# Dispatch phase: loop re-indexed by round and quad, with the waits and offsets of every engine's step rewritten

A Trainium2 kernel in raw Bass, reviewed for correctness before it was run.

## The reference

~~~python
import numpy as np
import jax
import jax.numpy as jnp
def _softmax(x, axis=-1):
    return jax.nn.softmax(x, axis=axis)
def _gelu(x):
    return jax.nn.gelu(x, approximate=True)
def _silu(x):
    return jax.nn.silu(x)
def _sigmoid(x):
    return jax.nn.sigmoid(x)
def _layernorm(x, axis=-1, eps=1e-05):
    m = jnp.mean(x, axis=axis, keepdims=True)
    v = jnp.var(x, axis=axis, keepdims=True)
    return (x - m) / jnp.sqrt(v + eps)
def _scatter_add(tgt, idx, src, axis=0):
    return tgt.at[idx].add(src)
def _segment_sum(src, seg, n):
    return jax.ops.segment_sum(src, seg, n)
kernel_name = 'mk_seq_preln_d1_jaxref_r8_9fd931'
def setup_inputs(seed: int=0):
    np.random.seed(seed)
    _w = jnp.asarray
    def _L0_attn_setup():
        import jax, jax.numpy as jnp
        import numpy as np
        N_EMBD = 128
        N_HEAD = 16
        HEAD_DIM = N_EMBD // N_HEAD
        KV_RANK = 32
        Q_RANK = 64
        ROPE_DIM = 32
        B, T = (2, 256)
        EPS = 1e-06
        def _rope_tables(T, dim):
            inv_freq = 1.0 / 10000.0 ** (np.arange(0, dim, 2, dtype=np.float32) / dim)
            t = np.arange(T, dtype=np.float32)
            freqs = np.outer(t, inv_freq)
            emb = np.concatenate([freqs, freqs], -1)
            return (jnp.asarray(np.cos(emb)), jnp.asarray(np.sin(emb)))
        def _apply_rope(x, cos, sin):
            d2 = x.shape[-1] // 2
            x1, x2 = (x[..., :d2], x[..., d2:])
            rot = jnp.concatenate([-x2, x1], axis=-1)
            return x * cos[None, None, :, :] + rot * sin[None, None, :, :]
        key = jax.random.key(seed)
        ks = jax.random.split(key, 10)
        def w(k, fan_in, fan_out):
            return jax.random.normal(k, (fan_in, fan_out), dtype=jnp.float32) * fan_in ** (-0.5)
        return {'x': jax.random.normal(ks[0], (B, T, N_EMBD), dtype=jnp.float32), 'W_kv': w(ks[1], N_EMBD, KV_RANK), 'g_kv': jnp.ones((KV_RANK,), dtype=jnp.float32), 'W_kdec': w(ks[2], KV_RANK, N_HEAD * HEAD_DIM), 'W_vdec': w(ks[3], KV_RANK, N_HEAD * HEAD_DIM), 'W_q': w(ks[4], N_EMBD, Q_RANK), 'W_qdec': w(ks[5], Q_RANK, N_HEAD * HEAD_DIM), 'W_krope': w(ks[6], N_EMBD, N_HEAD * ROPE_DIM), 'W_qrope': w(ks[7], Q_RANK, N_HEAD * ROPE_DIM), 'W_o': w(ks[8], N_HEAD * HEAD_DIM, N_EMBD)}
    _L0_attn_in = _L0_attn_setup()
    def _L0_ffn_setup():
        import jax, jax.numpy as jnp
        import numpy as np
        T, Z, D_DIM = (8, 256, 128)
        N_EXP, P_SLOT, H = (64, 32, 128)
        LN_EPS = 1e-05
        key = jax.random.key(seed)
        k = jax.random.split(key, 5)
        s = 0.02
        return {'x': jax.random.normal(k[0], (T, Z, D_DIM), dtype=jnp.float32), 'phi_w': jax.random.normal(k[1], (N_EXP * P_SLOT, D_DIM), dtype=jnp.float32) * s, 'phi_b': jax.random.normal(k[2], (N_EXP * P_SLOT,), dtype=jnp.float32) * s, 'expert_w': jax.random.normal(k[3], (N_EXP, D_DIM, H), dtype=jnp.float32) * s, 'expert_b': jax.random.normal(k[4], (N_EXP, H), dtype=jnp.float32) * s}
    _L0_ffn_in = _L0_ffn_setup()
    _d = {'L0_attn_x': _L0_attn_in['x'], 'L0_attn_W_kv': _L0_attn_in['W_kv'], 'L0_attn_g_kv': _L0_attn_in['g_kv'], 'L0_attn_W_kdec': _L0_attn_in['W_kdec'], 'L0_attn_W_vdec': _L0_attn_in['W_vdec'], 'L0_attn_W_q': _L0_attn_in['W_q'], 'L0_attn_W_qdec': _L0_attn_in['W_qdec'], 'L0_attn_W_krope': _L0_attn_in['W_krope'], 'L0_attn_W_qrope': _L0_attn_in['W_qrope'], 'L0_attn_W_o': _L0_attn_in['W_o'], 'L0_ffn_phi_w': _L0_ffn_in['phi_w'], 'L0_ffn_phi_b': _L0_ffn_in['phi_b'], 'L0_ffn_expert_w': _L0_ffn_in['expert_w'], 'L0_ffn_expert_b': _L0_ffn_in['expert_b']}
    _x0 = _d['L0_attn_x']
    _d['L0_attn_x'] = jax.random.normal(jax.random.fold_in(jax.random.key(seed), 1), (16, 256, 128), dtype=_x0.dtype)
    del _x0
    return _d
def reference(L0_attn_x, L0_attn_W_kv, L0_attn_g_kv, L0_attn_W_kdec, L0_attn_W_vdec, L0_attn_W_q, L0_attn_W_qdec, L0_attn_W_krope, L0_attn_W_qrope, L0_attn_W_o, L0_ffn_phi_w, L0_ffn_phi_b, L0_ffn_expert_w, L0_ffn_expert_b):
    def _L0_attn_ref(x, W_kv, g_kv, W_kdec, W_vdec, W_q, W_qdec, W_krope, W_qrope, W_o):
        import jax, jax.numpy as jnp
        import numpy as np
        N_EMBD = 128
        N_HEAD = 16
        HEAD_DIM = N_EMBD // N_HEAD
        KV_RANK = 32
        Q_RANK = 64
        ROPE_DIM = 32
        B, T = (2, 256)
        EPS = 1e-06
        def _rope_tables(T, dim):
            inv_freq = 1.0 / 10000.0 ** (np.arange(0, dim, 2, dtype=np.float32) / dim)
            t = np.arange(T, dtype=np.float32)
            freqs = np.outer(t, inv_freq)
            emb = np.concatenate([freqs, freqs], -1)
            return (jnp.asarray(np.cos(emb)), jnp.asarray(np.sin(emb)))
        def _apply_rope(x, cos, sin):
            d2 = x.shape[-1] // 2
            x1, x2 = (x[..., :d2], x[..., d2:])
            rot = jnp.concatenate([-x2, x1], axis=-1)
            return x * cos[None, None, :, :] + rot * sin[None, None, :, :]
        Bx, Tx, C = x.shape
        kv_c = x @ W_kv
        kv_c = kv_c * jax.lax.rsqrt(jnp.mean(kv_c * kv_c, axis=-1, keepdims=True) + EPS) * g_kv
        q_c = x @ W_q
        def heads(y, d):
            return y.reshape(Bx, Tx, N_HEAD, d).transpose(0, 2, 1, 3)
        k_content = heads(kv_c @ W_kdec, HEAD_DIM)
        v = heads(kv_c @ W_vdec, HEAD_DIM)
        q_content = heads(q_c @ W_qdec, HEAD_DIM)
        k_rope = heads(x @ W_krope, ROPE_DIM)
        q_rope = heads(q_c @ W_qrope, ROPE_DIM)
        cos, sin = _rope_tables(Tx, ROPE_DIM)
        q_rope = _apply_rope(q_rope, cos, sin)
        k_rope = _apply_rope(k_rope, cos, sin)
        q = jnp.concatenate([q_content, q_rope], axis=-1)
        k = jnp.concatenate([k_content, k_rope], axis=-1)
        scale = 1.0 / jnp.sqrt(jnp.float32(q.shape[-1]))
        scores = jnp.einsum('bhqd,bhkd->bhqk', q, k) * scale
        causal = jnp.tril(jnp.ones((Tx, Tx), dtype=bool))
        scores = jnp.where(causal[None, None], scores, jnp.float32(-jnp.inf))
        attn = jax.nn.softmax(scores, axis=-1)
        out = jnp.einsum('bhqk,bhkd->bhqd', attn, v)
        out = out.transpose(0, 2, 1, 3).reshape(Bx, Tx, N_HEAD * HEAD_DIM)
        return out @ W_o
    def _L0_ffn_ref(x, phi_w, phi_b, expert_w, expert_b):
        import jax, jax.numpy as jnp
        import numpy as np
        T, Z, D_DIM = (8, 256, 128)
        N_EXP, P_SLOT, H = (64, 32, 128)
        LN_EPS = 1e-05
        t, z, d = x.shape
        n = expert_w.shape[0]
        p = phi_w.shape[0] // n
        logits = (jnp.einsum('tzd,ed->tze', x, phi_w) + phi_b).reshape(t, z, n, p)
        D = jax.nn.softmax(logits, axis=3)
        C = jax.nn.softmax(logits, axis=2)
        X_tilde = jnp.einsum('tznp,tzd->npd', D, x)
        X_tilde = jnp.clip(X_tilde, -33000.0, 65000.0)
        mu = jnp.mean(X_tilde, axis=-1, keepdims=True)
        var = jnp.mean(jnp.square(X_tilde - mu), axis=-1, keepdims=True)
        X_tilde = (X_tilde - mu) * jax.lax.rsqrt(var + LN_EPS)
        X_tilde = jnp.tanh(X_tilde)
        Y_tilde = jnp.einsum('npd,ndH->npH', X_tilde, expert_w) + expert_b[:, None, :]
        Y = jnp.einsum('tznp,npH->tzH', C, Y_tilde)
        return Y
    x = L0_attn_x
    x = x + _L0_attn_ref(_layernorm(x, axis=-1), L0_attn_W_kv, L0_attn_g_kv, L0_attn_W_kdec, L0_attn_W_vdec, L0_attn_W_q, L0_attn_W_qdec, L0_attn_W_krope, L0_attn_W_qrope, L0_attn_W_o)
    x = x + _L0_ffn_ref(_layernorm(x, axis=-1), L0_ffn_phi_w, L0_ffn_phi_b, L0_ffn_expert_w, L0_ffn_expert_b)
    return x
_drawn_inputs = setup_inputs
def setup_inputs(seed=0):
    import zlib
    import numpy as np
    out = dict(_drawn_inputs(seed))
    spreads = {'L0_attn_g_kv': (1.0, 0.2)}
    factors = {'L0_ffn_phi_b': 38.371}
    for name, (base, spread) in spreads.items():
        noise = np.random.default_rng([zlib.crc32(name.encode()), seed]).standard_normal(out[name].shape)
        drawn = base * np.exp(spread * noise) if base else spread * noise
        out[name] = jnp.asarray(drawn.astype(out[name].dtype))
    for name, factor in factors.items():
        out[name] = (out[name] * factor).astype(out[name].dtype)
    return out
~~~

## The kernel before

This version passed the check below.

Parts that the change does not touch are left out, as marked.

~~~python
import concourse.bass as bass
from concourse import mybir
from contextlib import ExitStack
F32 = mybir.dt.float32
F32R = mybir.dt.float32r
BF16 = mybir.dt.bfloat16
F16 = mybir.dt.float16
ALU = mybir.AluOpType
ACT = mybir.ActivationFunctionType
AX = mybir.AxisListType
BATCH, T, D = 16, 256, 128
HEADS, HD, ROPE = 16, 8, 32
QR, KVR = 64, 32
SCALE = float(HD + ROPE) ** -0.5
GROUPS, PER = 4, 4
EXPERTS, SLOTS = 64, 32
NS = EXPERTS * SLOTS
HALF, HALF_E = NS // 2, EXPERTS // 2
TILES = BATCH * T // 128
LN_EPS, RMS_EPS = 1e-5, 1e-6
CLIP_LOW, CLIP_HIGH = -33000.0, 65000.0
UNITS = 9
STACKED = 16 * 30
PLACES = [{(0, 1): 0, (0, 0): 1, (1, 1): 2}, {(0, 0): 0, (1, 1): 1, (0, 1): 2}]
CHUNK = 512
STEPS = BATCH * T // CHUNK
NCH = NS // 128
def wait(eng, sem, value):
    if isinstance(value, int) and value <= 0:
        return
    eng.wait_ge(sem, value)
class Chain:
    def __init__(self, eng, sem):
        self.eng, self.sem, self.per, self.n, self.base = eng, sem, None, 0, 0
    def start(self, turn):
        if self.per is None and self.n:
            self.per = self.n
        self.base, self.n = (turn * self.per if self.per else 0), 0
    def link(self, ins):
        self.n += 1
        ins.then_inc(self.sem, 1)
        self.eng.wait_ge(self.sem, self.base + self.n)
def settle(eng, passed):
    eng.sem_inc(passed, 1)
def layernorm(dve, passed, link, src, stats, moments, var, rstd, var_ready, rstd_ready, turn, dst):
    for i in range(2):
        ins = dve.bn_stats(stats[:, i, :], src[:, i, :])
# ... lines 48 to 51 left out
    link(ins)
    dve.tensor_scalar(var[:, :], moments[:, :, 1], LN_EPS, None, ALU.add).then_inc(var_ready, 1)
    wait(dve, rstd_ready, turn)
    for i in range(2):
        ins = dve.tensor_scalar(dst[:, i, :], src[:, i, :], moments[:, i, 0:1], rstd[:, i:i + 1],
                                ALU.subtract, ALU.mult)
    return ins
def layer_kernel(nc, x, w_qkv, w_k, w_q, w_kcv, w_qc, g_kv, w_o, phi_t, phi_b, exp_w, exp_b,
                 c_ident, c_rope, c_mask, c_ones, c_same, c_dshift, c_cshift, c_expert,
                 content_d, max_d, out):
    with ExitStack() as stack:
        def sb(name, shape, dt=F32):
            return stack.enter_context(nc.sbuf_tensor(name, shape, dt))
# ... lines 65 to 78 left out
def attention(nc, x, w_qkv, w_k, w_q, w_kcv, w_qc, g_kv, w_o, c_ident, c_rope, c_mask,
              c_ones, content_d, max_d, x2, xn2, xT2h, xT2l, ident):
    with ExitStack() as stack:
        def sb(name, shape, dt=F32):
            return stack.enter_context(nc.sbuf_tensor(name, shape, dt))
        def pb(name, shape, dt=F32):
            return stack.enter_context(nc.psum_tensor(name, shape, dt))
        def sem(name):
            return stack.enter_context(nc.semaphore(name))
# ... lines 88 to 162 left out
        LOADS = 19
        def steps(eng, step):
            step(-1, 1, False, False, True)
            step(0, 0, False, True, True)
# ... lines 167 to 175 left out
        with nc.Block() as block:
# ... lines 177 to 241 left out
            def _(pool):
# ... lines 243 to 249 left out
                def step(pair, par, prev, cur, nxt):
                    k = 2 * pair + par
                    def inverse_root(src, ready, dst, done, turn):
                        wait(pool, ready, turn)
                        pool.tensor_tensor(dst[:, :], src[:, :], power[:, :],
                                           ALU.pow).then_inc(done, 1)
# ... lines 256 to 486 left out
            def _(pe):
# ... lines 488 to 491 left out
                def step(pair, par, prev, cur, nxt):
                    k = 2 * pair + par
                    def project(n):
# ... lines 495 to 499 left out
                        for a in range(2):
# ... lines 501 to 506 left out
                            elif a == 0:
                                passes = ((wqch[:, :], q), (wqcl[:, :], q))
                            else:
                                passes = ((wkcv[:, 0, :], kv),)
                            for i, (w, m) in enumerate(passes):
# ... lines 512 to 514 left out
                    def keys_by_queries(u):
                        if u < 2:
                            wait(pe, max_read, 8 * k - 1 + u)
                        else:
                            wait(pe, exp_done, 8 * (k - 1) + u - 1)
                        for e, h in enumerate(unit_heads(u)):
                            bank = score[:, 2 * (u % 2) + e, :]
                            for i, j in ((0, 0), (0, 1), (1, 1)):
                                at = 128 * PLACES[e][i, j]
                                ins = pe.matmul(bank[:, at:at + 128],
                                                ks[1 - par][:, h, 128 * i:128 * i + 128],
                                                qs[1 - par][:, h, 128 * j:128 * j + 128],
                                                start=True, stop=True)
                        ins.then_inc(st_done, 1)
                    def queries_by_keys(u):
                        if u < 2:
                            wait(pe, exp_done, 8 * k - 1 + u)
                        else:
                            wait(pe, max_read, 8 * k + u - 1)
                        for e, h in enumerate(unit_heads(u)):
                            bank = score[:, 2 * (u % 2) + e, :]
                            pe.matmul(bank[:, 0:256], identb[:, :],
                                      mask[:, :, :].rearrange("p a t -> p (a t)"), start=True,
                                      stop=False, skip_group_check=True)
                            for i, j, at in ((0, 0, 0), (1, 1, 128), (1, 0, 256)):
                                ins = pe.matmul(bank[:, at:at + 128],
                                                qs[par][0:120, h, 128 * i:128 * i + 128],
                                                ks[par][0:120, h, 128 * j:128 * j + 128],
                                                start=False, stop=True, skip_group_check=True)
                        ins.then_inc(rows_done, 1)
                    def weigh(g):
                        wait(pe, masked, 8 * (k - 1) + 2 * g + 2)
                        for i, q in ((0, 0), (0, 1), (1, 1)):
                            for den in range(2):
                                for j in range(GROUPS):
                                    h = PER * j + g
                                    w = ones[:, g, :] if den else \
                                        vp[:, 1 - par, i, 32 * h:32 * h + 32]
                                    at = 128 * PLACES[j % 2][i, q]
                                    to = T * den + 128 * q
                                    ins = pe.matmul(
                                        acc[32 * j:32 * j + 32, to:to + 128], w,
                                        pt[:, g % 2, j, at:at + 128],
                                        start=(g == 0 and i == q == den == 0),
                                        stop=(g == 3 and i == q), skip_group_check=True)
                        ins.then_inc(pv_done, 1)
                    if cur:
# ... lines 562 to 649 left out
def dispatch(nc, phi_t, phi_b, exp_w, exp_b, c_dshift, c_expert, xn2, xT2h, xT2l, ident, phT_h,
             phT_l, mcT, yt):
    with ExitStack() as stack:
        def sb(name, shape, dt=F32):
            return stack.enter_context(nc.sbuf_tensor(name, shape, dt))
        def pb(name, shape, dt=F32):
            return stack.enter_context(nc.psum_tensor(name, shape, dt))
        def sem(name):
            return stack.enter_context(nc.semaphore(name))
# ... lines 659 to 673 left out
        mdT = sb("mdT", [3 * HALF_E, 2, 128], F32R)
        mc = sb("mc", [128, TILES, SLOTS])
        mc2, mcm, resc = sb("mc2", [128, SLOTS]), sb("mcm", [128, 2, SLOTS]), sb("resc", [128, SLOTS])
        mcp = sb("mcp", [128, 3, SLOTS], BF16)
# ... lines 678 to 688 left out
        loaded, ew_in, filled, cast, setup_done = (sem("d_loaded"), sem("ew_in"), sem("d_filled"),
                                                   sem("d_cast"), sem("d_setup"))
        d_in = [sem(f"d_in{i}") for i in range(4)]
        xd_in = [sem(f"xd_in{i}") for i in range(4)]
        b_in, bpart_ready, bias_in = sem("b_in"), sem("bpart_ready"), sem("bias_in")
        lg_done, md_ready, mc_read, md_ps, mdT_ready = (sem("lg_done"), sem("md_ready"),
                                                        sem("mc_read"), sem("md_ps"),
                                                        sem("mdT_ready"))
        mcm_ready, passed = sem("mcm_ready"), sem("d_passed")
        mcp_ready, mc_ps, mcT_ready = sem("mcp_ready"), sem("mc_ps"), sem("mcT_ready")
        shifted, exp_done, den_ready, scaled, summed = (sem("shifted"), sem("d_exp"),
                                                        sem("den_ready"), sem("scaled"),
                                                        sem("summed"))
        xs_ready = sem("xs_ready")
        c_set, c_md, c_mc, c_den, c_ex = (sem("d_chain_setup"), sem("d_chain_md"),
                                          sem("d_chain_mc"), sem("d_chain_den"),
                                          sem("d_chain_ex"))
        sv_ready, sr_ready = sem("sv_ready"), sem("sr_ready")
        x_ps, sx_ready, th_ready, th_ps, thT_ready, y_ps, y_ready = (
            sem("x_ps"), sem("sx_ready"), sem("th_ready"), sem("th_ps"), sem("thT_ready"),
            sem("d_y_ps"), sem("d_y_ready"))
        def steps(eng, step):
            def at(quad, r):
                return [None if not 0 <= 4 * quad + r - lag < 2 * TILES else
                        int(4 * quad + r - lag >= TILES) for lag in (0, 1, 3)]
            for half in range(2):
                for r in range(4):
                    step(half * TILES // 4, r, *at(half * TILES // 4, r))
                with eng.Fori(half * TILES // 4 + 1, (half + 1) * TILES // 4) as quad:
                    for r in range(4):
                        step(quad, r, half, half, half)
            for r in range(3):
                step(2 * TILES // 4, r, *at(2 * TILES // 4, r))
        with nc.Block() as block:
            @block.sync
            def _(sp):
                sp.dma_start(braw[:, :], phi_b.rearrange("(s c) -> s c", c=NCH)).then_inc(b_in, 16)
                sp.dma_start(xs[:, :], phi_t).then_inc(loaded, 16)
                sp.dma_start(raw[0:96, :], c_dshift).then_inc(loaded, 16)
                sp.dma_start(eb[:, :], exp_b).then_inc(ew_in, 16)
                sp.dma_start(e_rows[:, :, :], c_expert).then_inc(ew_in, 16)
                sp.wait_ge(filled, 1)
                for i in range(3):
                    sp.wait_ge(bpart_ready, i + 1)
                    sp.dma_start(bias[32 * i:32 * i + 1, :].rearrange("a (s c) -> a s c", c=NCH),
                                 bpart[:, i, :]).then_inc(bias_in, 16)
                def step(quad, r, make, shifts, use):
                    u = 4 * quad + r
                    if make is not None:
                        t = u - TILES * make
                        at = bass.ds(128 * t, 128)
                        wait(sp, lg_done, u - 3)
                        for dst, src in ((xth[r][:, :], xT2h[:, at]), (xtl[r][:, :], xT2l[:, at])):
                            sp.dma_start(dst.bitcast(F32), src.bitcast(F32)).then_inc(d_in[r], 16)
                    if shifts is not None:
                        at = bass.ds(u - 1 - TILES * shifts, 1)
                        wait(sp, summed, u - 4)
                        sp.dma_start(xd[(r - 1) % 4][:, :], xn2[:, at, :]
                                     .rearrange("p a d -> p (a d)")).then_inc(xd_in[(r - 1) % 4], 16)
                    if isinstance(quad, int) and quad == 0 and r == 3:
                        sp.dma_start(ew[:, :, :], exp_w.rearrange("n d h -> d n h")
                                     ).then_inc(ew_in, 16)
                steps(sp, step)
            @block.gpsimd
            def _(pool):
                for n, (place, value) in enumerate(((bias[:, :], 0.0), (ones_b[:, :], 1.0),
                                                    (mdp[:, 2, :].bitcast(F32), 0.0),
                                                    (power[:, :], -0.5))):
                    pool.memset(place, value).then_inc(filled, 1)
                    pool.wait_ge(filled, n + 1)
                cmc = Chain(pool, c_mc)
                def step(quad, r, make, shifts, use):
                    u = 4 * quad + r
                    if shifts is not None:
                        wait(pool, den_ready, u)
                        w = e[:, (r - 1) % 4, :].rearrange("p (n s) -> p n s", s=SLOTS)
                        pool.tensor_tensor(w, w, rden[:, (r - 1) % 2, :].unsqueeze(2)
                                           .broadcast_to([128, HALF_E, SLOTS]),
                                           ALU.mult).then_inc(scaled, 1)
                    if make == 1:
                        t = u - TILES
                        cmc.start(t)
                        wait(pool, mcm_ready, t + 1)
                        wait(pool, mc_ps, t)
                        wait(pool, mcp_ready, t)
                        link = cmc.link
                        settle(pool, passed)
                        link(pool.tensor_copy(mcp[:, 0, :], mcm[:, r % 2, :]))
                        link(pool.tensor_tensor(resc[:, :], mcm[:, r % 2, :], mcp[:, 0, :],
                                                ALU.subtract))
                        settle(pool, passed)
                        link(pool.tensor_copy(mcp[:, 1, :], resc[:, :]))
                        pool.tensor_tensor(mcp[:, 2, :], resc[:, :], mcp[:, 1, :],
                                           ALU.subtract).then_inc(mcp_ready, 1)
                steps(pool, step)
                for g in range(4):
                    pool.wait_ge(sv_ready, g + 1)
                    pool.tensor_tensor(sr[:, g % 2, :], sv[:, g % 2, :], power[:, :],
                                       ALU.pow).then_inc(sr_ready, 1)
            @block.scalar
            def _(act):
                act.wait_ge(loaded, 32)
                act.activation(phT_h[:, :], xs[:, :], ACT.Copy).then_inc(cast, 1)
                act.activation(shift[:, :], raw[0:96, :], ACT.Copy).then_inc(cast, 1)
                act.activation(identb[:, :], ident[:, :], ACT.Copy).then_inc(cast, 1)
                def step(quad, r, make, shifts, use):
                    u = 4 * quad + r
                    if shifts is not None:
                        b = (r - 1) % 2
                        wait(act, md_ps, u)
                        wait(act, shifted, u - 2)
                        act.activation(mdT[:, b, :], tp[0:96, 0, 0:128],
                                       ACT.Copy).then_inc(mdT_ready, 1)
                        wait(act, shifted, u)
                        wait(act, summed, u - 4)
                        act.activation(e[:, (r - 1) % 4, :], lg[:, b, :],
                                       ACT.Exp).then_inc(exp_done, 1)
                        if shifts == 1:
                            t = u - 1 - TILES
                            wait(act, mc_ps, t + 1)
                            act.activation(mcT[:, bass.ds(128 * t, 128)],
                                           tp[0:96, 1, 0:64].bitcast(BF16),
                                           ACT.Copy).then_inc(mcT_ready, 1)
                steps(act, step)
                for g in range(4):
                    act.wait_ge(sx_ready, g + 1)
                    wait(act, th_ps, g - 1)
                    for i in range(4):
                        ins = act.activation(th[:, g % 2, i, :],
                                             lg[:, 0, 512 * (g % 2) + 128 * i:
                                                512 * (g % 2) + 128 * i + 128], ACT.Tanh,
                                             bias=nb[:, g % 2, i:i + 1],
                                             scale=sr[:, g % 2, i:i + 1])
# ... lines 822 to 828 left out
            def _(dve):
                setup, cmd = Chain(dve, c_set), Chain(dve, c_md)
                cden, cex = Chain(dve, c_den), Chain(dve, c_ex)
                dve.wait_ge(b_in, 16)
                rest = braw
                for i in range(3):
                    dve.tensor_copy(bpart[:, i, :], rest[:, :]).then_inc(bpart_ready, 1)
                    if i < 2:
                        dve.wait_ge(bpart_ready, i + 1)
                        setup.link(dve.tensor_tensor(brest[:, :], rest[:, :], bpart[:, i, :],
                                                     ALU.subtract))
                        rest = brest
                dve.wait_ge(cast, 1)
                dve.tensor_tensor(phT_l[:, :], xs[:, :], phT_h[:, :].bitcast(F32),
                                  ALU.subtract).then_inc(setup_done, 1)
                def step(quad, r, make, shifts, use):
                    u = 4 * quad + r
                    if make is not None:
                        t = u - TILES * make
                        b = r % 2
                        by_slot = lg[:, b, :].rearrange("p (n s) -> p n s", s=SLOTS)
                        by_expert = lg[:, b, :].rearrange("p (n s) -> p s n", s=SLOTS)
                        cmd.start(u)
                        wait(dve, lg_done, u + 1)
                        wait(dve, md_ps, u)
                        wait(dve, md_ready, u)
                        cmd.link(dve.tensor_reduce(md[:, :], by_slot, AX.X, ALU.max))
                        cmd.link(dve.tensor_copy(mdp[:, 0, :], md[:, :]))
                        dve.tensor_tensor(mdp[:, 1, :], md[:, :], mdp[:, 0, :].bitcast(F32),
                                          ALU.subtract).then_inc(md_ready, 1)
                        mc_t = mc[:, bass.ds(t, 1), :].rearrange("p a s -> p (a s)")
                        if make == 1:
                            wait(dve, mcm_ready, t)
                        dve.tensor_reduce(mc_t if make == 0 else mc2[:, :], by_expert, AX.X,
                                          ALU.max).then_inc(mc_read, 1)
                    if shifts is not None:
                        cden.start(u - 1)
                        wait(dve, exp_done, u)
                        wait(dve, scaled, u - 2)
                        wait(dve, den_ready, u - 1)
                        cden.link(dve.tensor_reduce(
                            den[:, :], e[:, (r - 1) % 4, :].rearrange("p (n s) -> p n s", s=SLOTS),
                            AX.X, ALU.add))
                        dve.reciprocal(rden[:, (r - 1) % 2, :], den[:, :]).then_inc(den_ready, 1)
                    if make == 1:
                        wait(dve, mc_read, u + 1)
                        wait(dve, mcp_ready, t - 1)
                        dve.tensor_tensor(mcm[:, b, :], mc2[:, :], mc_t,
                                          ALU.max).then_inc(mcm_ready, 1)
                    if isinstance(quad, int) and use is not None and r == 2 and quad > 0:
                        dve.wait_ge(summed, TILES * (use + 1))
                        dve.tensor_scalar(xs[:, HALF * use:HALF * use + HALF], xacc[:, :],
                                          CLIP_LOW, CLIP_HIGH, ALU.max,
                                          ALU.min).then_inc(xs_ready, 1)
                steps(dve, step)
                for g in range(4):
                    dve.wait_ge(x_ps, g + 1)
                    wait(dve, th_ready, g - 1)
                    src = lg[:, 0, 512 * (g % 2):512 * (g % 2) + 512]
                    for i in range(4):
                        ins = dve.bn_stats(st[:, i, :], src[:, 128 * i:128 * i + 128])
                    cex.link(ins)
                    for i in range(4):
                        ins = dve.bn_aggr(mo[:, i, :], st[:, i, :])
                    cex.link(ins)
                    dve.tensor_scalar(sv[:, g % 2, :], mo[:, :, 1], LN_EPS, None,
                                      ALU.add).then_inc(sv_ready, 1)
                    dve.wait_ge(sr_ready, g + 1)
# ... lines 897 to 900 left out
                        dve.tensor_copy(yt[:, 4 * g - 4:4 * g, :].rearrange("p i h -> p (i h)"),
                                        xacc[:, 512 * ((g - 1) % 2):512 * ((g - 1) % 2) + 512]
                                        ).then_inc(y_ready, 1)
                dve.wait_ge(y_ps, 4)
                dve.tensor_copy(yt[:, 12:16, :].rearrange("p i h -> p (i h)"),
                                xacc[:, 512:1024]).then_inc(y_ready, 1)
            @block.tensor
            def _(pe):
                pe.wait_ge(cast, 3)
                pe.wait_ge(filled, 3)
                pe.wait_ge(setup_done, 1)
                pe.wait_ge(bias_in, 48)
                def step(quad, r, make, shifts, use):
                    u = 4 * quad + r
                    if shifts is not None:
                        wait(pe, md_ready, u)
                        wait(pe, mdT_ready, u - 1)
                        pe.transpose(tp[0:96, 0, 0:128],
                                     mdp[:, :, :].bitcast(F32).rearrange("p a n -> p (a n)"),
                                     ident[:, :]).then_inc(md_ps, 1)
                    if make is not None:
                        b = r % 2
                        wait(pe, d_in[r], 32 * (quad + 1))
                        wait(pe, exp_done, u - 1)
                        for j in range(2):
                            w = slice(HALF * make + 512 * j, HALF * make + 512 * j + 512)
                            bank = lg[:, b, 512 * j:512 * j + 512]
                            pe.matmul(bank, ones_b[:, :], bias[:, w], start=True, stop=False)
                            pe.matmul(bank, xth[r][:, :], phT_h[:, w], start=False, stop=False)
                            pe.matmul(bank, xth[r][:, :], phT_l[:, w], start=False, stop=False)
                            ins = pe.matmul(bank, xtl[r][:, :], phT_h[:, w], start=False,
                                            stop=True)
                        ins.then_inc(lg_done, 1)
                    if shifts is not None:
                        b = (r - 1) % 2
                        wait(pe, mdT_ready, u)
                        wait(pe, mc_read, u)
                        for j in range(2):
                            ins = pe.matmul(lg[:, b, 512 * j:512 * j + 512], mdT[:, b, :],
                                            shift[:, 512 * j:512 * j + 512], start=False,
                                            stop=True, skip_group_check=True)
                        ins.then_inc(shifted, 1)
                    if use is not None:
                        b = (r - 3) % 4
                        first = isinstance(quad, int) and r == 3 and quad < 2 * TILES // 4
                        last = isinstance(quad, int) and r == 2 and quad > 0
                        wait(pe, scaled, u - 2)
                        wait(pe, xd_in[b], 16 * (quad + (1 if r == 3 else 0)))
                        if first:
                            wait(pe, xs_ready, use)
                        for j in range(2):
                            ins = pe.matmul(xacc[:, 512 * j:512 * j + 512], xd[b][:, :],
                                            e[:, b, 512 * j:512 * j + 512], start=first,
                                            stop=last, skip_group_check=True)
                        ins.then_inc(summed, 1)
                    if shifts == 1:
                        t = u - 1 - TILES
                        wait(pe, mcp_ready, t + 1)
                        wait(pe, mcT_ready, t)
                        pe.transpose(tp[0:96, 1, 0:64].bitcast(BF16),
                                     mcp[:, :, :].rearrange("p a n -> p (a n)"),
                                     identb[:, :]).then_inc(mc_ps, 1)
                steps(pe, step)
                pe.wait_ge(xs_ready, 2)
                pe.wait_ge(exp_done, 2 * TILES)
                pe.wait_ge(ew_in, 48)
                def slots(g):
                    wait(pe, th_ready, g - 1)
                    for i in range(4):
                        c = 4 * g + i
                        ins = pe.transpose(lg[:, 0, 512 * (g % 2) + 128 * i:
# ... lines 972 to 975 left out
                for g in range(4):
# ... lines 977 to 987 left out
                    for i in range(4):
                        c = 4 * g + i
                        at = slice(512 * (g % 2) + 128 * i, 512 * (g % 2) + 128 * i + 128)
                        pe.matmul(xacc[:, at], e_rows[:, c, :], eb[:, :], start=True, stop=False,
                                  skip_group_check=True)
                        for n in range(4):
                            ins = pe.matmul(xacc[32 * n:32 * n + 32, at],
                                            thT[:, g % 2, i, 32 * n:32 * n + 32],
                                            ew[:, 4 * c + n, :], start=False, stop=True,
                                            skip_group_check=True)
                    ins.then_inc(y_ps, 1)
                pe.wait_ge(y_ready, 4)
                pe.wait_ge(mcT_ready, TILES)
def combine(nc, phi_b, c_cshift, c_same, x2, xT2h, xT2l, ident, phT_h, phT_l, mcT, yt, out):
    with ExitStack() as stack:
        def sb(name, shape, dt=F32):
            return stack.enter_context(nc.sbuf_tensor(name, shape, dt))
        def pb(name, shape, dt=F32):
            return stack.enter_context(nc.psum_tensor(name, shape, dt))
        def sem(name):
            return stack.enter_context(nc.semaphore(name))
# ... lines 1009 to 1021 left out
        loaded, cast = sem("c_loaded"), sem("c_cast")
        lg_done, exp_done, sum_ready, den_ps = (sem("c_lg"), sem("c_exp"), sem("c_sum"),
                                                sem("c_den"))
        scaled, y_ps, yT_ready, t_ps, res_ready = (sem("c_scaled"), sem("c_y"), sem("c_yT"),
# ... lines 1026 to 1028 left out
        out_v = out.rearrange("b (i p) d -> p (b i) d", p=128)
        def steps(eng, step):
            step(0, 0, True, False, False)
            step(0, 1, True, True, False)
            with eng.Fori(1, STEPS // 2) as pair:
                step(pair, 0, True, True, True)
                step(pair, 1, True, True, True)
            step(STEPS // 2, 0, False, True, True)
            step(STEPS // 2, 1, False, False, True)
        with nc.Block() as block:
            @block.sync
            def _(sp):
                sp.dma_start(rawc[:, :], c_cshift).then_inc(loaded, 16)
                sp.dma_start(same[:, :], c_same).then_inc(loaded, 16)
                sp.dma_start(sbias[:, :], phi_b.rearrange("(c s) -> s c", s=128),
                             allow_slow_non_contiguous=True).then_inc(loaded, 16)
                def step(pair, par, make, use, end):
                    q = 2 * pair + par
                    if end:
                        wait(sp, res_ready, q - 1)
                        sp.dma_start(out_v[:, bass.ds(4 * (q - 2), 4), :],
                                     res[:, par]).then_inc(stored[par], 16)
                steps(sp, step)
# ... lines 1052 to 1054 left out
            def _(act):
                act.wait_ge(loaded, 48)
                act.activation(shift[:, :], rawc[:, :], ACT.Copy).then_inc(cast, 1)
                def step(pair, par, make, use, end):
                    q = 2 * pair + par
                    if end:
                        wait(act, y_ps, q - 1)
                        wait(act, t_ps, q - 2)
                        act.activation(yT[:, :], yps[:, :], ACT.Copy).then_inc(yT_ready, 1)
                    if make:
                        wait(act, y_ps, q - 1)
                        for c in range(NCH):
                            wait(act, lg_done, NCH * q + c + 1)
                            act.activation(e[par][:, c, :], lg[:, c % 4, :], ACT.Exp,
                                           bias=sbias[:, c:c + 1]).then_inc(exp_done, 1)
                steps(act, step)
            @block.vector
            def _(dve):
                adds, recs = Chain(dve, c_add), Chain(dve, c_rec)
                def step(pair, par, make, use, end):
                    q = 2 * pair + par
                    def add(c):
                        wait(dve, exp_done, NCH * q + c + 1)
                        if c == 1:
                            wait(dve, den_ps, q)
                        first = e[par][:, 0, :] if c == 1 else esum[:, :]
                        ins = dve.tensor_tensor(esum[:, :], first, e[par][:, c, :], ALU.add)
                        if c == NCH - 1:
                            ins.then_inc(sum_ready, 1)
                        else:
                            adds.link(ins)
                    def scale(j):
# ... lines 1087 to 1090 left out
                    adds.start(q)
                    if make:
                        add(1)
                    if use:
                        recs.start(q - 1)
                        wait(dve, den_ps, q)
                        wait(dve, scaled, 4 * (q - 1))
                        recs.link(dve.reciprocal(rden[:, :], dps[:, :]))
                    for j in range(4):
                        if use:
                            scale(j)
                        if make:
                            for c in range(2 + 3 * j, min(5 + 3 * j, 14)):
                                add(c)
                        if j == 1 and end:
                            wait(dve, t_ps, q - 1)
                            wait(dve, stored[par], 16 * (pair - 1))
                            dve.tensor_tensor(res[:, par], tps[:, :]
                                              .rearrange("p (i d) -> p i d", i=4),
                                              x2[:, bass.ds(4 * (q - 2), 4), :],
                                              ALU.add).then_inc(res_ready, 1)
                    if make:
                        add(14)
                        add(15)
                steps(dve, step)
            @block.tensor
            def _(pe):
                pe.wait_ge(cast, 1)
                pe.wait_ge(loaded, 48)
                def step(pair, par, make, use, end):
                    q = 2 * pair + par
                    at = bass.ds(CHUNK * q, CHUNK)
                    def logits(c):
                        wait(pe, exp_done, NCH * q + c - 3)
                        bank = lg[:, c % 4, :]
                        w = slice(128 * c, 128 * c + 128)
                        pe.matmul(bank, shift[:, :], mcT[:, at], start=True, stop=False)
                        pe.matmul(bank, phT_h[:, w], xT2h[:, at], start=False, stop=False)
                        pe.matmul(bank, phT_h[:, w], xT2l[:, at], start=False, stop=False)
                        pe.matmul(bank, phT_l[:, w], xT2h[:, at], start=False,
                                  stop=True).then_inc(lg_done, 1)
                    if make:
                        logits(0)
                        logits(1)
                    if end:
# ... lines 1136 to 1140 left out
                        ins.then_inc(t_ps, 1)
                    if use:
                        wait(pe, sum_ready, q)
                        wait(pe, scaled, 4 * (q - 1))
                        pe.matmul(dps[:, :], same[:, :], esum[:, :], start=True,
                                  stop=True).then_inc(den_ps, 1)
                    if make:
                        for c in range(2, 6):
                            logits(c)
                    for j in range(4):
                        if use:
                            wait(pe, scaled, 4 * (q - 1) + j + 1)
                            if j == 0:
# ... lines 1154 to 1157 left out
                            if j == 3:
                                ins.then_inc(y_ps, 1)
                        if make:
                            for c in range(6 + 3 * j, min(9 + 3 * j, NCH)):
                                logits(c)
                steps(pe, step)
                pe.wait_ge(res_ready, STEPS)
def kernel(**inputs):
# ... lines 1166 to 1178 left out
    rope = np.tile(rope, (GROUPS, 1, 1)).astype(np.float32)
# ... lines 1180 to 1208 left out
    args = [nc.dram_tensor(f"in_{n}", v.shape, F32, kind="ExternalInput").ap()
            for n, v in arrays.items()]
    content_d = nc.dram_tensor("content_d", (2, 128, 2 * T), F16, kind="Internal").ap()
    max_d = nc.dram_tensor("max_d", (2 * HEADS, T), F16, kind="Internal").ap()
    out = nc.dram_tensor("out", (BATCH, T, D), F32, kind="ExternalOutput").ap()
# ... lines 1214 to 1217 left out
~~~

## The change

The dispatch pipeline runs 67 steps over two expert halves. The change replaces the single running quad index with a round number known at build time and a quad that restarts at zero, so tile offsets and the first and last matmul of each accumulation follow directly from the round. The sync engine's two waits per step become one wait on `summed`. That count trails the tensor engine's steps and is meant to cover reuse of both the `xth`/`xtl` buffers and the `xd` buffers.

~~~diff
--- before.py
+++ after.py
@@ -707,19 +707,19 @@
         x_ps, sx_ready, th_ready, th_ps, thT_ready, y_ps, y_ready = (
             sem("x_ps"), sem("sx_ready"), sem("th_ready"), sem("th_ps"), sem("thT_ready"),
             sem("d_y_ps"), sem("d_y_ready"))
         def steps(eng, step):
-            def at(quad, r):
-                return [None if not 0 <= 4 * quad + r - lag < 2 * TILES else
-                        int(4 * quad + r - lag >= TILES) for lag in (0, 1, 3)]
-            for half in range(2):
+            def rounds(u):
+                return [None if not 0 <= u - lag < 2 * TILES else int(u - lag >= TILES)
+                        for lag in (0, 1, 3)]
+            for rnd in range(2):
                 for r in range(4):
-                    step(half * TILES // 4, r, *at(half * TILES // 4, r))
-                with eng.Fori(half * TILES // 4 + 1, (half + 1) * TILES // 4) as quad:
+                    step(rnd, 0, r, *rounds(TILES * rnd + r))
+                with eng.Fori(1, TILES // 4) as quad:
                     for r in range(4):
-                        step(quad, r, half, half, half)
+                        step(rnd, quad, r, rnd, rnd, rnd)
             for r in range(3):
-                step(2 * TILES // 4, r, *at(2 * TILES // 4, r))
+                step(2, 0, r, *rounds(2 * TILES + r))
         with nc.Block() as block:
             @block.sync
             def _(sp):
                 sp.dma_start(braw[:, :], phi_b.rearrange("(s c) -> s c", c=NCH)).then_inc(b_in, 16)
@@ -731,22 +731,21 @@
                 for i in range(3):
                     sp.wait_ge(bpart_ready, i + 1)
                     sp.dma_start(bias[32 * i:32 * i + 1, :].rearrange("a (s c) -> a s c", c=NCH),
                                  bpart[:, i, :]).then_inc(bias_in, 16)
-                def step(quad, r, make, shifts, use):
-                    u = 4 * quad + r
+                def step(rnd, quad, r, make, shifts, use):
+                    t = 4 * quad + r
+                    u = TILES * rnd + t
+                    wait(sp, summed, u - 4)
                     if make is not None:
-                        t = u - TILES * make
                         at = bass.ds(128 * t, 128)
-                        wait(sp, lg_done, u - 3)
                         for dst, src in ((xth[r][:, :], xT2h[:, at]), (xtl[r][:, :], xT2l[:, at])):
                             sp.dma_start(dst.bitcast(F32), src.bitcast(F32)).then_inc(d_in[r], 16)
                     if shifts is not None:
-                        at = bass.ds(u - 1 - TILES * shifts, 1)
-                        wait(sp, summed, u - 4)
+                        at = bass.ds(t - 1 + TILES * (rnd - shifts), 1)
                         sp.dma_start(xd[(r - 1) % 4][:, :], xn2[:, at, :]
                                      .rearrange("p a d -> p (a d)")).then_inc(xd_in[(r - 1) % 4], 16)
-                    if isinstance(quad, int) and quad == 0 and r == 3:
+                    if isinstance(quad, int) and rnd == 0 and r == 3:
                         sp.dma_start(ew[:, :, :], exp_w.rearrange("n d h -> d n h")
                                      ).then_inc(ew_in, 16)
                 steps(sp, step)
             @block.gpsimd
@@ -756,18 +755,18 @@
                                                     (power[:, :], -0.5))):
                     pool.memset(place, value).then_inc(filled, 1)
                     pool.wait_ge(filled, n + 1)
                 cmc = Chain(pool, c_mc)
-                def step(quad, r, make, shifts, use):
-                    u = 4 * quad + r
+                def step(rnd, quad, r, make, shifts, use):
+                    t = 4 * quad + r
+                    u = TILES * rnd + t
                     if shifts is not None:
                         wait(pool, den_ready, u)
                         w = e[:, (r - 1) % 4, :].rearrange("p (n s) -> p n s", s=SLOTS)
                         pool.tensor_tensor(w, w, rden[:, (r - 1) % 2, :].unsqueeze(2)
                                            .broadcast_to([128, HALF_E, SLOTS]),
                                            ALU.mult).then_inc(scaled, 1)
                     if make == 1:
-                        t = u - TILES
                         cmc.start(t)
                         wait(pool, mcm_ready, t + 1)
                         wait(pool, mc_ps, t)
                         wait(pool, mcp_ready, t)
@@ -790,10 +789,11 @@
                 act.wait_ge(loaded, 32)
                 act.activation(phT_h[:, :], xs[:, :], ACT.Copy).then_inc(cast, 1)
                 act.activation(shift[:, :], raw[0:96, :], ACT.Copy).then_inc(cast, 1)
                 act.activation(identb[:, :], ident[:, :], ACT.Copy).then_inc(cast, 1)
-                def step(quad, r, make, shifts, use):
-                    u = 4 * quad + r
+                def step(rnd, quad, r, make, shifts, use):
+                    t = 4 * quad + r
+                    u = TILES * rnd + t
                     if shifts is not None:
                         b = (r - 1) % 2
                         wait(act, md_ps, u)
                         wait(act, shifted, u - 2)
@@ -803,11 +803,11 @@
                         wait(act, summed, u - 4)
                         act.activation(e[:, (r - 1) % 4, :], lg[:, b, :],
                                        ACT.Exp).then_inc(exp_done, 1)
                         if shifts == 1:
-                            t = u - 1 - TILES
-                            wait(act, mc_ps, t + 1)
-                            act.activation(mcT[:, bass.ds(128 * t, 128)],
+                            tile = t - 1 + TILES * (rnd - shifts)
+                            wait(act, mc_ps, tile + 1)
+                            act.activation(mcT[:, bass.ds(128 * tile, 128)],
                                            tp[0:96, 1, 0:64].bitcast(BF16),
                                            ACT.Copy).then_inc(mcT_ready, 1)
                 steps(act, step)
                 for g in range(4):
@@ -840,12 +840,12 @@
                         rest = brest
                 dve.wait_ge(cast, 1)
                 dve.tensor_tensor(phT_l[:, :], xs[:, :], phT_h[:, :].bitcast(F32),
                                   ALU.subtract).then_inc(setup_done, 1)
-                def step(quad, r, make, shifts, use):
-                    u = 4 * quad + r
+                def step(rnd, quad, r, make, shifts, use):
+                    t = 4 * quad + r
+                    u = TILES * rnd + t
                     if make is not None:
-                        t = u - TILES * make
                         b = r % 2
                         by_slot = lg[:, b, :].rearrange("p (n s) -> p n s", s=SLOTS)
                         by_expert = lg[:, b, :].rearrange("p (n s) -> p s n", s=SLOTS)
                         cmd.start(u)
@@ -874,9 +874,9 @@
                         wait(dve, mc_read, u + 1)
                         wait(dve, mcp_ready, t - 1)
                         dve.tensor_tensor(mcm[:, b, :], mc2[:, :], mc_t,
                                           ALU.max).then_inc(mcm_ready, 1)
-                    if isinstance(quad, int) and use is not None and r == 2 and quad > 0:
+                    if isinstance(quad, int) and use is not None and r == 2 and rnd > 0:
                         dve.wait_ge(summed, TILES * (use + 1))
                         dve.tensor_scalar(xs[:, HALF * use:HALF * use + HALF], xacc[:, :],
                                           CLIP_LOW, CLIP_HIGH, ALU.max,
                                           ALU.min).then_inc(xs_ready, 1)
@@ -909,19 +909,21 @@
                 pe.wait_ge(cast, 3)
                 pe.wait_ge(filled, 3)
                 pe.wait_ge(setup_done, 1)
                 pe.wait_ge(bias_in, 48)
-                def step(quad, r, make, shifts, use):
-                    u = 4 * quad + r
+                def step(rnd, quad, r, make, shifts, use):
+                    t = 4 * quad + r
+                    u = TILES * rnd + t
                     if shifts is not None:
                         wait(pe, md_ready, u)
                         wait(pe, mdT_ready, u - 1)
                         pe.transpose(tp[0:96, 0, 0:128],
                                      mdp[:, :, :].bitcast(F32).rearrange("p a n -> p (a n)"),
                                      ident[:, :]).then_inc(md_ps, 1)
                     if make is not None:
                         b = r % 2
-                        wait(pe, d_in[r], 32 * (quad + 1))
+                        turn = TILES // 4 * rnd + quad
+                        wait(pe, d_in[r], 32 * (turn + 1))
                         wait(pe, exp_done, u - 1)
                         for j in range(2):
                             w = slice(HALF * make + 512 * j, HALF * make + 512 * j + 512)
                             bank = lg[:, b, 512 * j:512 * j + 512]
@@ -941,23 +943,24 @@
                                             stop=True, skip_group_check=True)
                         ins.then_inc(shifted, 1)
                     if use is not None:
                         b = (r - 3) % 4
-                        first = isinstance(quad, int) and r == 3 and quad < 2 * TILES // 4
-                        last = isinstance(quad, int) and r == 2 and quad > 0
+                        first = isinstance(quad, int) and r == 3
+                        last = isinstance(quad, int) and r == 2
+                        turn = TILES // 4 * rnd + quad
                         wait(pe, scaled, u - 2)
-                        wait(pe, xd_in[b], 16 * (quad + (1 if r == 3 else 0)))
+                        wait(pe, xd_in[b], 16 * (turn + (1 if r == 3 else 0)))
                         if first:
                             wait(pe, xs_ready, use)
                         for j in range(2):
                             ins = pe.matmul(xacc[:, 512 * j:512 * j + 512], xd[b][:, :],
                                             e[:, b, 512 * j:512 * j + 512], start=first,
                                             stop=last, skip_group_check=True)
                         ins.then_inc(summed, 1)
                     if shifts == 1:
-                        t = u - 1 - TILES
-                        wait(pe, mcp_ready, t + 1)
-                        wait(pe, mcT_ready, t)
+                        tile = t - 1 + TILES * (rnd - shifts)
+                        wait(pe, mcp_ready, tile + 1)
+                        wait(pe, mcT_ready, tile)
                         pe.transpose(tp[0:96, 1, 0:64].bitcast(BF16),
                                      mcp[:, :, :].rearrange("p a n -> p (a n)"),
                                      identb[:, :]).then_inc(mc_ps, 1)
                 steps(pe, step)
~~~

## The check

The check is the build for the chip, then a run in the instruction-level simulator with its race detector on. The run must end, and the outputs must be finite and agree with the reference within bounds. The ways it can end:

A. it passes
B. a data race: two accesses to the same memory (SBUF, PSUM or DRAM) that nothing orders, a PSUM bank conflict among them
C. a semaphore race: a wait that different increments can meet, or an increment or clear that is not ordered with a wait and can change what the wait sees
D. deadlock or hang: instructions wait on each other for ever, whether the build finds the cycle, the simulator stops, or the run times out
E. NaN or inf turns up in an output or on the way
F. wrong values: finite, but they differ from the reference by more than the check allows
G. a read of memory that was never written or still holds another tile's data, or an access out of bounds
H. the build refuses the kernel: no space, an operand or instruction that the hardware rules do not allow, or a check of the builder such as low-precision accumulation
I. the chip stops the program with an error

## The review, before the run

TILES = 32, so each round has 32 steps and u runs from 0 to 66. Make runs for u in 0..63, shifts for 1..64 and use for 3..66.

**Sync engine, xth/xtl reuse (highest risk).** Buffer r is filled at step u and read by the `lg` matmuls of the same PE step. It is refilled at u+4. The old guard was `wait(sp, lg_done, u - 3)`, which requires PE step u-4 to have finished its logits. The new guard is `wait(sp, summed, u - 4)`.

`summed` first rises at PE step 3, so it equals v-2 after PE step v. For u ≥ 5, `summed >= u-4` means PE step u-2 has finished. PE matmuls complete in program order, so the logits of step u-4 are done and the guard is even stricter than before.

At u = 4 (rnd 0, quad 1, r 0) the threshold is 0 and the wait passes at once. The old code required `lg_done >= 1` there.

- Steps 0 to 3 have no effective wait on SP either, since their thresholds are negative or zero.
- SP therefore issues the step 4 DMAs into `xth[0]` and `xtl[0]` straight after the step 3 DMAs and the `ew` load.
- Before the loop SP waits only on `filled` and `bpart_ready`, and neither depends on PE step 0.
- PE cannot start step 0 until `cast` 3, `setup_done` 1 and `bias_in` 48, so it is probably still in setup when SP reaches step 4.

Two accesses to `xth[0]`/`xtl[0]` are thus unordered against the step 4 DMA write: the step 0 DMA write and the step 0 matmul reads. Sharing SP's queue does not help. The Trainium skill's "DMA: Bandwidth & Descriptors" page says DMAs on one queue are not ordered, and that only the completion semaphore orders them.

**d_in[0].** The same hole reaches this semaphore. PE step 0 waits for 32, while four DMAs of 16 each can be in flight on it. The step 4 increments can help meet the step 0 wait. This is a semaphore race with the same cause. The conflicting buffer write comes before its own completion increment, so the memory conflict is the likelier first report.

**xd reuse.** `xd[(r-1)%4]` is first written at u = 1..4 and rewritten from u = 5, where `summed >= 1` covers PE step 3's read. Safe, and unchanged in effect.

**Other d_in and xd_in counts.** `turn = 8*rnd + quad` equals the old quad, so `32*(turn+1)` and `16*(turn + ...)` give the same numbers. Safe.

**Indices.**
- `t-1+TILES*(rnd-shifts)` gives 31 at rnd 1, r 0 (shifts 0) and 31 at rnd 2, r 0 (shifts 1). Otherwise it gives t-1. Safe.
- The `mcT` and `mcp` tile number uses the same expression. Safe.
- `cmc.start(t)` and `mc[:, bass.ds(t, 1), :]` match the old `u - TILES*make` wherever make is set. Safe.

**Accumulation ends.**
- `first` holds at u = 3 and u = 35, which are uses 0 and 32.
- `last` holds at u = 34 and u = 66. At u = 2, use is None.
- The clip on DVE needs rnd > 0 and r = 2, giving the same two places. Safe.

**Deadlock.** SP step u needs only PE step u-2, and PE step u-2 needs loads from SP steps up to u-2. The extra waits at u = 65 and 66 ask for 61 and 62, and `summed` reaches 64. No cycle.

**Uninitialised reads, shapes, numerics, PSUM.** Operands, dtypes and bank use are unchanged. Values could go wrong only if the step 4 data reached `xth[0]` or `xtl[0]` before PE step 0 read it.

The place that deserves the least trust is SP's merged wait at u = 4.

Chances: A 4%, B 67%, C 23%, D 1%, E 1%, F 2%, G 1%, H 1%, I 0%.

Forecast: B

## The result

The version failed with a data race.

~~~text
RaceCondition: Single-core race (core 0)
WRITE(xth0) without proper synchronization with prior op READ(xth0) which is PE instruction #4279, but this WRITE is only synchronized with PE instructions through #4272. The current op is SDMA packets on HWDGE queue of SP (qSPDynamicHW) engines 0,1,2,3,4,5,6,7,8,9,10,11,12,13,14,15 (#647 on engine 0).
Prior Instruction I-5278 :  PE Matmult out=[dt.float32@lg_set+512:[[2048, 128], [1, 512]]] in=[dt.float32r@phT_l_set+512:[[2048, 128], [1, 512]], dt.float32r@xth0_set:[[128, 128], [1, 128]]] start_tensor_calc=False stop_tensor_calc=False tile_size=(128, 128) tile_position=(0, 0) 
Current Instruction I-4156 :  SP DMACopy out=[dt.float32@xth0_set:[[128, 128], [1, 128]]] in=[dt.float32@xT2h_set:R[SP_tmp_4154][[4096, 128], [1, 128]]] queue=qSPDynamicHW mode=Copy oob_is_err=True cce_op=AluOpType.bypass single_packet=False ant_dge_precooked=False  update:S[d_in0]+=16
~~~

## The repair

A later version passed the same check. Against the failing version:

~~~diff
--- before.py
+++ after.py
@@ -741,18 +741,19 @@
                         for dst, src in ((xth[r][:, :], xT2h[:, at]), (xtl[r][:, :], xT2l[:, at])):
                             sp.dma_start(dst.bitcast(F32), src.bitcast(F32)).then_inc(d_in[r], 16)
                     if shifts is not None:
                         at = bass.ds(t - 1 + TILES * (rnd - shifts), 1)
                         sp.dma_start(xd[(r - 1) % 4][:, :], xn2[:, at, :]
                                      .rearrange("p a d -> p (a d)")).then_inc(xd_in[(r - 1) % 4], 16)
                     if isinstance(quad, int) and rnd == 0 and r == 3:
                         sp.dma_start(ew[:, :, :], exp_w.rearrange("n d h -> d n h")
                                      ).then_inc(ew_in, 16)
+                        sp.wait_ge(lg_done, 1)
                 steps(sp, step)
             @block.gpsimd
             def _(pool):
                 for n, (place, value) in enumerate(((bias[:, :], 0.0), (ones_b[:, :], 1.0),
                                                     (mdp[:, 2, :].bitcast(F32), 0.0),
                                                     (power[:, :], -0.5))):
                     pool.memset(place, value).then_inc(filled, 1)
                     pool.wait_ge(filled, n + 1)
                 cmc = Chain(pool, c_mc)
~~~

## Why

**The fault.** The sync engine's step lost `wait(sp, lg_done, u - 3)`, which guarded the refill of `xth[r]` and `xtl[r]`. It now relies on one merged line, `wait(sp, summed, u - 4)`, for these buffers as well as for `xd`.

**The arithmetic.** `lg_done` rises once per PE step from step 0 to step 63. `summed` rises only when `use is not None`, which starts at step 3. After PE step v (v ≥ 3), `summed` equals v - 2.

- For u ≥ 5, `summed >= u - 4` means PE step u - 2 has finished its `xacc` matmuls, which covers the reads of step u - 4. At u = 5 the count 1 comes from step 3, while the old read of slot 1 was in step 1.
- At u = 4 the threshold is 0, so the wait demands nothing. The old line demanded `lg_done >= 1`.

Step u = 4 is `rnd` 0, `quad` 1, `r` 0: the first trip of the first `Fori`. It refills `xth[0]` and `xtl[0]`, which PE step 0 reads. SP's earlier waits are on `filled` and `bpart_ready`, and steps 0 to 3 have negative thresholds that `wait` skips. Nothing SP has passed therefore depends on PE step 0.

**Reading the message.** The write is SP's DMA into `xth0`, with a source address in a register (`R[SP_tmp_4154]`), so it belongs to a loop step. The read is a matmul with `phT_l_set+512` into `lg_set+512`, which means `make` 0, `j` 1 and `b` 0.

Step 0 has no transpose, because `shifts` is None. Its matmuls run bias, `phT_h`, `phT_l`, `xtl` for `j` 0, then bias, `phT_h`, `phT_l` for `j` 1. The named read is the seventh. The tool's gap, #4279 against #4272, is also seven. This fits SP being synchronized with no matmul of step 0 at all, provided the numbering counts these matmuls and not the waits. The read cannot be from a later trip of `r` 0, since for u ≥ 5 the merged wait covers it.

**The repair.** It adds one line, `sp.wait_ge(lg_done, 1)`, at the end of SP's step u = 3. The first `lg_done` increment is on the last logits matmul of PE step 0, after all its reads of `xth[0]` and `xtl[0]`. SP cannot issue the step 4 loads before that.

The line restores exactly the order the old guard gave at u = 4, so it cures the fault and does not merely silence the check. It also closes two related gaps, because PE step 0 has by then passed `wait(pe, d_in[r], 32 * (turn + 1))`. The step 0 loads have landed, and step 4's increments can no longer help meet that wait.

No cycle arises. Everything PE step 0 needs from SP (setup loads, bias copies, step 0 tiles) is issued before the new wait.

The enclosing `if` for the `ew` load is only where the line was put, since it runs once at the right step. The round and quad re-indexing stays in the passing version, so it is not the fault.

**Not settled.** The report names only the `xth0` read. Whether the checker would also have flagged `xtl0`, the two DMA writes against each other, or `d_in[0]` is not shown. Nor is it shown whether any value went wrong.

## On a chip

It could do harm: if the step 4 DMA landed before PE step 0 finished reading `xth[0]` or `xtl[0]`, that tile's logits would mix in another tile's data and come out finite but wrong. This rests on the code, which leaves the two unordered, and on the Trainium skill's "Trainium Architecture — The Big Picture", which says engines run in parallel and synchronize only through semaphores. Whether the timing would make it happen is not run.

## The review in hindsight

The review was right in letter and place. The deciding step was to test the merged wait at its smallest threshold instead of trusting the general formula: "At u = 4 (rnd 0, quad 1, r 0) the threshold is 0 and the wait passes at once. The old code required `lg_done >= 1` there." It then checked that no earlier wait of SP depends on PE step 0, which closes the last way out. It also ranked the buffer conflict ahead of the `d_in[0]` race, and the buffer conflict is what was reported.

One flaw is the timing guess that PE "is probably still in setup when SP reaches step 4". Nothing counted supported it, and the report lists PE's read as the prior operation, so it does not bear out a write ahead of the read. The verdict did not need the guess, since missing order was enough.

## What to carry to other kernels

When one semaphore replaces another as a buffer guard, compare when each first rises, not only how they relate in steady state. A counter that starts three steps later can be stricter for nearly every step and still ask for nothing at the first reuse. Work out the threshold at the first refill of each slot with real numbers; a threshold of 0 is no wait. Then check whether any earlier wait on that engine already covers the reader.
